# A change to a kernel

A Trainium2 kernel in raw Bass. Each change is traced through the code before it is run; then its result is given, and at the end why.

## The inputs

From the reference program:

~~~python
kernel_name = 'mk_decoder_postln_d2_seqx_r8_b21ea7'
~~~

The reference program's inputs, by name, type and shape:

~~~text
x: float32 [8, 128, 128]
ctx_1024: float32 [8, 128, 128]
fside_BxSxS2_0: float32 [8, 128, 128]
mask_BxSxS2_ik1: int32 [8, 128, 128]
L0_attn_Wq: float32 [128, 128]
L0_attn_bq: float32 [128]
L0_attn_Wk: float32 [128, 128]
L0_attn_bk: float32 [128]
L0_attn_Wv: float32 [128, 128]
L0_attn_bv: float32 [128]
L0_attn_Wo: float32 [128, 128]
L0_attn_bo: float32 [128]
L0_xattn_wq_k: float32 [128, 128]
L0_xattn_wq_b: float32 [128]
L0_xattn_wk_k: float32 [128, 128]
L0_xattn_wk_b: float32 [128]
L0_xattn_wv_k: float32 [128, 128]
L0_xattn_wv_b: float32 [128]
L0_xattn_wo_k: float32 [128, 128]
L0_xattn_wo_b: float32 [128]
L0_ffn_base_w: float32 [128, 128]
L0_ffn_base_b: float32 [128]
L0_ffn_lora_A: float32 [8, 128, 16]
L0_ffn_lora_B: float32 [8, 16, 128]
L0_ffn_router_w: float32 [8, 128]
L0_ffn_router_b: float32 [8]
L1_attn_W1: float32 [128, 128]
L1_attn_bias1: float32 [128]
L1_attn_W2: float32 [128, 128]
L1_attn_bias2: float32 [128]
L1_attn_memory_weights: float32 [41, 128]
L1_xattn_W_Q: float32 [16, 128, 8]
L1_xattn_W_K: float32 [16, 128, 8]
L1_xattn_W_V: float32 [16, 128, 8]
L1_xattn_g_w: float32 [128, 128]
L1_xattn_g_b: float32 [128]
L1_xattn_out_w: float32 [128, 128]
L1_xattn_out_b: float32 [128]
L1_ffn_w1_w: float32 [512, 128]
L1_ffn_w1_s: float32 [512]
L1_ffn_w2_w: float32 [512, 128]
L1_ffn_w2_s: float32 [512]
L1_ffn_h1_w: float32 [512, 512]
L1_ffn_h1_s: float32 [512]
L1_ffn_h2_w: float32 [512, 512]
L1_ffn_h2_s: float32 [512]
L1_ffn_w3_w: float32 [128, 512]
L1_ffn_w3_s: float32 [128]
~~~

## The kernel

This version passes the check below. Parts that the changes do not touch are left out, as marked.

~~~python
from contextlib import ExitStack
import math
import concourse.bass as bass
from concourse import mybir
from concourse.alu_op_type import AluOpType as ALU
F32 = mybir.dt.float32
BF16 = mybir.dt.bfloat16
I32 = mybir.dt.int32
ACT = mybir.ActivationFunctionType
AX = mybir.AxisListType
B, S, D = 8, 128, 128
H, DH = 16, 8
PAIRS = B // 2
HG = 4
COLG = 32
GROUPS = H // HG
UNITS = 2 * GROUPS
E_, R_ = 8, 16
TAPS = 40
PE_TAPS = 20
POOL_TAPS = 6
DVE_TAPS = TAPS - PE_TAPS - POOL_TAPS
PRODUCTS = 3
CHUNKS = 1
HID = 512
KT = HID // 128
EPS = 1e-5
SCALE = 1.0 / math.sqrt(DH)
MASK_DIAG, MASK_HI, MASK_LO = 64000.0, 15616.0, 9.0
A0, A1, RET = 0, 1, 2
CORE_STEPS = 3 * PAIRS
COLS = dict(bq0=0, bk0=1, bq1=2, bk1=3, bias1=4, gb=5, s1=6, s2=10, sh1=14, sh2=18, mw=22)
NCOLS = 22 + TAPS + 1
ROWS = dict(bv0=0, bo0=1, bv1=2, bo1=3, base_b=4, bias2=5, out_b=6, s3=7)
STEPS = [(A0, 0), (A0, 1), (A0, 2), (A1, 0), (A0, 3), (A1, 1), (A1, 2), (A1, 3), (RET, 0), (RET, 1), (RET, 2), (RET, 3)]
STEP_OF = {cp: k for k, cp in enumerate(STEPS)}
SOFTMAX_UNITS = 2 * PAIRS * UNITS
assert all((core == RET) == (k >= 2 * PAIRS) for k, (core, j) in enumerate(STEPS))
def unit(u):
    core, j = STEPS[u // UNITS]
    e, g = (u // GROUPS) % 2, u % GROUPS
    return core, 2 * j + e, g, e
def head_of(g, i):
    return HG * i + g
def seq_no(core, b):
    return 2 * STEP_OF[core, b // 2] + b % 2
PLACE = {
# ... lines 48 to 57 left out
    def put(slot, *item):
        at.setdefault((slot // UNITS, slot % UNITS), []).append(item)
    def norm(n, j, start):
        for kind in ("rstd", "apply", "xT"):
            put(start + PLACE[f"{kind}{n}"], kind, n, j)
# ... lines 63 to 118 left out
def ffn_parts(layer):
    return KT if layer == 0 else KT // 2
PROLOGUE = [("projK", 0, 0), ("bd", A0, 0), ("projQ0", 0), ("bd", A0, 1), ("projV", 0, 0),
            ("projK", 0, 1), ("bd", A0, 2), ("bd", A0, 3), ("projQ0", 1), ("projV", 0, 1)]
MISC_USES = dict(rT=1, y=1, xT=1, projQ1=1, projK=1, projV=1, projK4=2, projQ0=1, route=1, gatedT=1, experts=1,
                 projP=1, memY=1, projQ4=2, silu=1, center=1, spread=1, retY=1, ffY=1, taps=1)
TAPS_DONE = 2 * DVE_TAPS + CHUNKS
WALK_STEPS = CORE_STEPS + 5
def build(nc, t):
# ... lines 128 to 137 left out
    with ExitStack() as ctx:
        def sb(name, shape, dt=F32):
            return ctx.enter_context(nc.sbuf_tensor(name, shape, dt))
        def sem(name):
            return ctx.enter_context(nc.semaphore(name))
        X = sb("X", [128, B, D])
        XB = sb("XB", [128, B, D])
        Z = sb("Z", [128, B, D])
# ... lines 146 to 187 left out
        PADW = TAPS - 1 + S
# ... lines 189 to 229 left out
        ps = ctx.enter_context(nc.psum_tensor("ps", [128, 8, 512], F32))
# ... lines 231 to 289 left out
        def scores_ps(u):
            return ps[:, (0, 1, 3)[u % 3] if u < SOFTMAX_UNITS else (1, 0)[u % 2], :]
        def misc(item, n=0):
            at = misc_at[item] + n
            return misc_ps[at % 2], at % 2, at // 2
        def wait_misc(engine, item, n=0):
            _, i, before = misc(item, n)
            engine.wait_ge(misc_ready[i], before + 1)
        def bcast(ap, n):
            return ap.unsqueeze(1).broadcast_to([128, n, ap.shape[-1]])
        def inner(ap, n):
            return ap.unsqueeze(2).broadcast_to([128, ap.shape[-1], n])
        def col(name, n=0):
            return cols[:, COLS[name] + n:COLS[name] + n + 1]
        def row(name):
            return rows[:, ROWS[name], :]
        def pair(tensor, j):
            return tensor[:, 2 * S * j:2 * S * (j + 1)]
        def norm_no(n, j):
            return norm_at[(n, j)]
# ... lines 310 to 313 left out
        def xT_no(n, j):
            return [i[1:] for i in order if i[0] == "xT"].index((n, j))
        def split_taps(first, n, c):
            return range(first + n * c // CHUNKS, first + n * (c + 1) // CHUNKS)
        def walk():
            for k in range(WALK_STEPS):
                for v in range(UNITS):
                    yield k, v, schedule.get((k, v), [])
        LAST = UNITS * CORE_STEPS
# ... lines 323 to 384 left out
        def ffn_ps(item):
            return ps[:, ffn_at[ffn_no[item]], :]
        def hid_reader(item):
            j, layer, m = item
            return hid_ready[layer], ffn_parts(layer) * j + m + 1
# ... lines 390 to 395 left out
        def xb_before(n, j):
            return xb_at[(n, j)] + 1
        def norm_rstd(n, j, pool):
            m = n if n < 5 else 0
            pool.wait_ge(mv_ready, norm_no(n, j) + 1)
            pool.tensor_tensor(rstd[:, m, 2 * j:2 * j + 2], vpe[:, m, 2 * j:2 * j + 2], mhalf[:, :].broadcast_to([128, 2]),
                               ALU.pow).then_inc(pool_own, 1)
            pool.wait_ge(pool_own, norm_no(n, j) + 1)
            pool.tensor_tensor(nmr[:, m, 2 * j:2 * j + 2], nmean[:, m, 2 * j:2 * j + 2], rstd[:, m, 2 * j:2 * j + 2],
                               ALU.mult).then_inc(rstd_ready, 1)
        @block.sync
        def _(sp):
            for name, dst in (("w0", w0[:, :, :]), ("xT0", xT0[:, :]), ("cols", cols[:, :]), ("bfc", bfc[:, :, :]),
                              ("rows", rows[:, :, :]), ("ident", ident[:, :]), ("ctxT", ctxT[:, :]), ("w1", w1[:, :, :]),
                              ("X", X[:, :, :]), ("maskI", maskI[:, :, :]), ("gT", gT[:, :, :]), ("wr", wr[:, :, :]),
                              ("xpos", xpos[:, :, :])):
                sp.dma_start(dst, t[name]).then_inc(ld[name], 16)
            def spread_heads(core, j):
                sp.wait_ge(zeroed_bd[j], 1)
                if core == RET:
                    sp.wait_ge(q4_ready, j + 1)
                    src = q4T
                else:
                    sp.wait_ge(kT_ready[core], j // 2 + 1)
                    src = kT[:, core, :]
                if core > A0:
                    sp.wait_ge(scores, UNITS * (STEP_OF[core - 1, j] + 1))
                for place in range(H):
                    g, i = place // HG, place % HG
                    h = head_of(g, i)
                    p = slice(DH * h, DH * (h + 1))
                    s_ = (src[p, 2 * S * j:2 * S * (j + 1)]).rearrange("p (b s) -> p b s", b=2)
                    sp.dma_start(bd[p, 2 * j:2 * j + 2, place, :], s_).then_inc(bd_ready[j][g], 16)
            for item in PROLOGUE:
                if item[0] == "bd":
                    spread_heads(*item[1:])
            for name, dst in (("wm", wm[:, :]), ("rbr", rbr[:, :]), ("wf", wf[:, :, :]), ("causalT", causalT[:, :]),
                              ("mats", mats[:, :, :])):
                sp.dma_start(dst, t[name]).then_inc(ld[name], 16)
            for k, v, items in walk():
                for item in items:
                    if item[0] == "bd":
                        spread_heads(*item[1:])
                    if item[:2] == ("apply", 5):
                        j = item[2]
                        sp.wait_ge(x_ready, norm_no(5, j) + 1)
                        sp.dma_start(t["out"][:, 2 * j:2 * j + 2, :], X[:, 2 * j:2 * j + 2, :]).then_inc(out_done, 16)
                if (k, v) == (STEP_OF[A0, 3] + 1, 2):
                    for groups in bd_ready:
                        for n in groups:
                            sp.wait_ge(n, 16 * HG * 2)
                    sp.wait_ge(masks, 1)
                    sp.wait_ge(vals_ready[0], 2)
                    sp.wait_ge(statT_ready[0], 2)
                    sp.dma_start(wh[:, :, :, :], t["wh"]).then_inc(ld["wh"], 16)
                if (k, v) == (8, 2):
                    sp.wait_ge(wT, 16 * GROUPS)
                    sp.wait_ge(scores, 16 * GROUPS)
                    sp.dma_start(wi[:, :, :], t["wi"]).then_inc(ld["wi"], 16)
                    sp.dma_start(wo3[:, :, :], t["wo3"]).then_inc(ld["wo3"], 16)
            sp.wait_ge(out_done, 16 * PAIRS)
# ... lines 457 to 477 left out
            def bass_diag(flat):
                return bass.AP(flat.tensor, flat.offset, [list(flat.ap[0]), [GROUPS * COLG, HG], [COLG + DH, GROUPS], [1, DH]])
# ... lines 480 to 495 left out
                    if item[0] == "recip":
                        c, b = item[1:]
                        n = seq_no(c, b)
                        pool.wait_ge(recip_ready, n + 1)
                        if n >= 2:
                            core, b_, _, _ = unit(GROUPS * (n - 2))
                            wait_misc(pool, ("rT", core, b_))
                        pool.tensor_copy(rexp[:, b % 2, :, :], inner(recip[:, b % 2, :], DH)).then_inc(rexp_ready, 1)
                    if item[0] == "taps":
                        j, c = item[1:]
                        for i in split_taps(TAPS - POOL_TAPS, POOL_TAPS, c):
                            if i == TAPS - POOL_TAPS:
                                continue
                            n = i - (TAPS - POOL_TAPS) + POOL_TAPS * j
                            pool.wait_ge(products, n - j)
                            pool.wait_ge(pool_taps, n)
                            pool.tensor_tensor(memP[:, j % 2, :, :], memP[:, j % 2, :, :], prod[:, n % PRODUCTS, :, :],
                                               ALU.add).then_inc(pool_taps, 1)
                    if item[0] == "rstd":
                        norm_rstd(item[1], item[2], pool)
                    if item[0] == "apply" and item[1] in bias_of:
                        n, j = item[1:]
                        pool.wait_ge(x_ready, norm_no(n, j) + 1)
                        pool.tensor_tensor(XB[:, 2 * j:2 * j + 2, :], X[:, 2 * j:2 * j + 2, :], bcast(row(bias_of[n]), 2),
                                           ALU.add).then_inc(xb_ready, 1)
        @block.scalar
        def _(act):
            def ready(item, n=0):
                bank, i, before = misc(item, n)
                act.wait_ge(misc_ready[i], before + 1)
                return bank
            def exps(u):
                core, b, g, e = unit(u)
                act.wait_ge(negmax, u + 1)
                if u >= 3:
                    act.wait_ge(probsT, u - 2)
                for i in range(HG):
                    last = act.activation(probs[:, u % 3, S * i:S * (i + 1)], scores_ps(u)[:, S * i:S * (i + 1)], ACT.Exp,
                                          bias=nmax[:, u % UNITS, i:i + 1],
                                          accum_out=rowsum[:, e, head_of(g, i):head_of(g, i) + 1])
                last.then_inc(probs_ready, 1)
            def run(item):
                kind, arg = item[0], item[1:]
                if kind == "projK":
                    c, h = arg
                    bank = ready(item)
                    act.activation(kT[:, c, 512 * h:512 * (h + 1)], bank, ACT.Identity,
                                   bias=col("bk0" if c == 0 else "bk1")).then_inc(kT_ready[c], 1)
                elif kind == "projQ0":
                    h, = arg
                    bank = ready(item)
                    act.wait_ge(consts, 1)
                    act.activation(statT[:, 0, 512 * h:512 * (h + 1)], bank, ACT.Identity, bias=bqs[:, 0:1],
                                   scale=SCALE).then_inc(statT_ready[0], 1)
                elif kind == "projQ1":
                    j, = arg
                    bank = ready(item)
                    act.activation(pair(statT[:, 1, :], j), bank[:, 0:2 * S], ACT.Identity, bias=bqs[:, 1:2],
                                   scale=SCALE).then_inc(statT_ready[1], 1)
                elif kind == "rT":
                    c, b = arg
                    bank = ready(item)
                    n = seq_no(c, b)
                    if n >= 2:
                        act.wait_ge(out_taken, n - 1)
                    act.copy(rTs[:, b % 2, :], bank[:, 0:S]).then_inc(rTs_ready, 1)
                elif kind == "xT":
                    n, j = arg
                    bank = ready(item)
                    act.copy(xTs[:, n, :] if n < 4 else x5T[:, j, :], bank[:, 0:2 * S]).then_inc(xTs_ready, 1)
                elif kind == "apply":
                    n, j = arg
                    m = n if n < 5 else 0
                    act.wait_ge(rstd_ready, norm_no(n, j) + 1)
                    if n < 5:
                        act.wait_ge(xb_ready, xb_before(n, j))
                    for b in (2 * j, 2 * j + 1):
                        last = act.activation(X[:, b, :], Z[:, b, :], ACT.Identity, bias=nmr[:, m, b:b + 1],
                                              scale=rstd[:, m, b:b + 1])
                    last.then_inc(x_ready, 1)
                elif kind == "gate":
                    j, = arg
                    act.wait_ge(lsub_ready, j + 1)
                    act.activation(lexp[:, :, :], lsub[:, :, :], ACT.Exp).then_inc(lexp_ready, 1)
                elif kind == "gatedT":
                    j, = arg
                    bank = ready(item)
                    act.copy(gatedT[:, :], bank[:, 0:2 * S]).then_inc(gatedT_ready, 1)
                elif kind == "projP":
                    j, = arg
                    bank = ready(item)
                    act.wait_ge(pads, 1)
                    if j >= 2:
                        act.wait_ge(taps_done, TAPS_DONE * (j - 1))
                    for e in range(2):
                        last = act.activation(pPad[:, j % 2, e, TAPS - 1:PADW], bank[:, S * e:S * (e + 1)], ACT.Identity,
                                              bias=col("bias1"), accum_out=ptime[:, j % 2, e:e + 1])
                    last.then_inc(p_ready, 1)
                elif kind == "tapW":
                    h, = arg
                    act.wait_ge(ld["ident"], 16)
                    act.wait_ge(consts, 2)
                    for n in range(PE_TAPS * h // 2, PE_TAPS * (h + 1) // 2):
                        last = act.activation(tapW[:, n, :], ident[:, :], ACT.Copy, scale=mwd[:, DVE_TAPS + n:DVE_TAPS + n + 1])
                    last.then_inc(tapW_ready, 1)
                elif kind == "taps":
                    j, c = arg
                    for i in split_taps(TAPS - POOL_TAPS, POOL_TAPS, c):
                        n = i - (TAPS - POOL_TAPS) + POOL_TAPS * j
                        src = pPad[:, j % 2, :, TAPS - 1 - i:TAPS - 1 - i + S]
                        if i == TAPS - POOL_TAPS:
                            act.wait_ge(p_ready, j + 1)
                            act.wait_ge(consts, 2)
                            if j >= 2:
                                wait_misc(act, ("memY", j - 2))
                            if j >= 1:
                                act.wait_ge(pool_taps, n)
                            act.activation(memP[:, j % 2, :, :], src, ACT.Copy, scale=mwd[:, i:i + 1]).then_inc(pool_taps, 1)
                        else:
                            if n >= PRODUCTS:
                                act.wait_ge(pool_taps, n - PRODUCTS + 1)
                            act.activation(prod[:, n % PRODUCTS, :, :], src, ACT.Copy, scale=mwd[:, i:i + 1]).then_inc(products, 1)
                elif kind == "silu":
                    j, = arg
                    bank = ready(item)
                    act.activation(pair(silu, j), bank[:, 0:2 * S], ACT.Silu, bias=col("gb")).then_inc(silu_ready, 1)
                elif kind == "center":
                    j, = arg
                    bank = ready(item)
                    if j >= 2:
                        act.wait_ge(rg_ready, j - 1)
                    act.copy(cen[:, j % 2, :], bank[:, 0:2 * S]).then_inc(cen_ready, 1)
                elif kind == "spread":
                    j, = arg
                    bank = ready(item)
                    act.wait_ge(pads, 1)
                    if j >= 1:
                        act.wait_ge(rg_ready, j)
                    act.activation(sd[:, :], bank[:, 0:2 * S], ACT.Sqrt, bias=epsc[:, :]).then_inc(sd_ready, 1)
                elif kind == "ff":
                    j, layer, m = arg
                    act.wait_ge(hid_ps, ffn_no[arg] + 1)
                    if layer == 0:
                        if KT * j + m >= 2:
                            act.wait_ge(hid_ready[0], KT * j + m - 1)
                        else:
                            act.wait_ge(probsT, SOFTMAX_UNITS)
                        act.activation(gateA[:, m % 2, :], ffn_ps(arg)[:, 0:2 * S], ACT.Silu,
                                       scale=col("s1", m)).then_inc(gateA_ready, 1)
                    else:
                        if j >= 2 and m == 0:
                            if layer == 1:
                                act.wait_ge(hid_ps, ffn_no[(j - 2, 2, 1)] + 1)
                            else:
                                wait_misc(act, ("ffY", j - 2))
                        if j < 2:
                            act.wait_ge(scores, UNITS * (STEP_OF[RET, layer - 1] + 1))
                        for half in range(2):
                            last = act.activation(hid[layer][:, j % 2, 2 * m + half, :],
                                                  ffn_ps(arg)[:, 2 * S * half:2 * S * (half + 1)], ACT.Gelu,
                                                  scale=col("sh1" if layer == 1 else "sh2", 2 * m + half))
                        last.then_inc(hid_ready[layer], 1)
            act.memzero(vpad[:, :, :, :]).then_inc(zeroed_vpad, 1)
            act.wait_ge(ld["cols"], 16)
            for item in PROLOGUE:
                run(item)
            exps(0)
            exps(1)
            for k, v, items in walk():
                u = UNITS * k + v
                for item in items:
                    run(item)
                if u + 2 < SOFTMAX_UNITS:
                    exps(u + 2)
        @block.vector
        def _(dve):
            own = [0]
            z_count = [0]
            tap_count = [0]
            def link(ins):
                own[0] += 1
                ins.then_inc(dve_own, 1)
                dve.wait_ge(dve_own, own[0])
            def ready(item, n=0):
                bank, i, before = misc(item, n)
                dve.wait_ge(misc_ready[i], before + 1)
                return bank
            def row_max(u):
                dve.wait_ge(scores, u + 1)
                dve.tensor_reduce(nmax[:, u % UNITS, :], scores_ps(u).rearrange("p (h k) -> p h k", h=HG), AX.X,
                                  ALU.max, negate=True).then_inc(negmax, 1)
            def take_weights(u):
                core, b, _, _ = unit(u)
                dve.wait_ge(probsT, u + 1)
                if u >= 3:
                    dve.wait_ge(pv, u - 2)
                src = probsT_ps.rearrange("p (h q) -> p h q", h=HG)
                if core == A0:
                    dve.tensor_copy(weightsT[:, u % 3, :, :], src).then_inc(wT, 1)
                else:
                    if u == UNITS * STEP_OF[A1, 0]:
                        dve.wait_ge(ld["gT"], 16)
                    dve.tensor_tensor(weightsT[:, u % 3, :, :], src, bcast(gT[:, b, :], HG), ALU.mult).then_inc(wT, 1)
            def decay(u):
                g = u % GROUPS
                dve.wait_ge(scores, u + 1)
                if u == 16 * GROUPS:
                    dve.wait_ge(ld["causalT"], 16)
                dve.wait_ge(pv, u - 2)
                dve.tensor_tensor(weightsT[:, u % 3, :, :], scores_ps(u).rearrange("p (h q) -> p h q", h=HG),
                                  bcast(causalT[:, :], HG), ALU.mult).then_inc(wT, 1)
            def stats(n, sequences, last_op):
                m = n if n < 5 else 0
                z_count[0] += len(sequences)
                last_op.then_inc(z_ready, len(sequences))
                dve.wait_ge(z_ready, z_count[0])
                for b in sequences:
                    last = dve.bn_stats(st6[:, b % 2, :], Z[:, b, :])
                link(last)
                for b in sequences:
                    last = dve.bn_aggr(mv[:, m, b, :], st6[:, b % 2, :])
                link(last)
            def add_eps(n, j):
                m = n if n < 5 else 0
                dve.tensor_scalar(vpe[:, m, 2 * j:2 * j + 2], mv[:, m, 2 * j:2 * j + 2, 1], EPS, None, ALU.add)
                dve.tensor_scalar(nmean[:, m, 2 * j:2 * j + 2], mv[:, m, 2 * j:2 * j + 2, 0], -1.0, None, ALU.mult).then_inc(mv_ready, 1)
            def add_pair(n, j, bank):
                dve.wait_ge(xb_ready, xb_before(n, j))
                stats(n, (2 * j, 2 * j + 1), dve.tensor_tensor(
                    Z[:, 2 * j:2 * j + 2, :], bank[:, 0:2 * D].rearrange("p (e d) -> p e d", e=2),
                    XB[:, 2 * j:2 * j + 2, :], ALU.add))
            def run(item):
                kind, arg = item[0], item[1:]
                if kind == "projV":
                    c, h = arg
                    bank = ready(item)
                    src = bank.rearrange("p (b d) -> p b d", b=4)
                    dst = vals[:, c, 4 * h:4 * h + 4, :]
                    if c == RET:
                        ins = dve.tensor_copy(dst, src)
                    else:
                        dve.wait_ge(ld["rows"], 16)
                        ins = dve.tensor_tensor(dst, src, bcast(row("bv0" if c == 0 else "bv1"), 4), ALU.add)
                    ins.then_inc(vals_ready[c], 1)
                elif kind == "projK4":
                    h, = arg
                    dst = statT[:, 2, 512 * h:512 * (h + 1)].rearrange("p (b s) -> p b s", b=4)
                    dve.wait_ge(ld["xpos"], 16)
                    bank = ready(item)
                    dve.tensor_tensor(dst, bank.rearrange("p (b s) -> p b s", b=4), bcast(xpos[:, 2, :], 4), ALU.mult).then_inc(k4_cos, 1)
                    bank = ready(item, 1)
                    if h:
                        dve.wait_ge(statT_ready[2], h)
                    for i, tmp in enumerate((qa, qb)):
                        last = dve.tensor_tensor(tmp[:, :, :], bank[:, 2 * S * i:2 * S * (i + 1)].rearrange("p (b s) -> p b s", b=2),
                                                 bcast(xpos[:, 3, :], 2), ALU.mult)
                    last.then_inc(k4_sin, 1)
                    dve.wait_ge(k4_sin, h + 1)
                    for i, tmp in enumerate((qa, qb)):
                        last = dve.tensor_tensor(dst[:, 2 * i:2 * i + 2, :], dst[:, 2 * i:2 * i + 2, :], tmp[:, :, :], ALU.add)
                    last.then_inc(statT_ready[2], 1)
                elif kind == "recip":
                    c, b = arg
                    dve.wait_ge(probs_ready, GROUPS * (seq_no(c, b) + 1))
                    if seq_no(c, b) >= 2:
                        dve.wait_ge(rexp_ready, seq_no(c, b) - 1)
                    dve.reciprocal(recip[:, b % 2, :], rowsum[:, b % 2, :]).then_inc(recip_ready, 1)
                elif kind == "outT":
                    c, b = arg
                    n = seq_no(c, b)
                    dve.wait_ge(rTs_ready, n + 1)
                    dve.wait_ge(pv, GROUPS * (n + 1))
                    if n >= 2:
                        core, b_, _, _ = unit(GROUPS * (n - 2))
                        wait_misc(dve, ("y", core, b_))
                    dve.tensor_tensor(outT[:, b % 2, :], out_ps[b % 2], rTs[:, b % 2, :], ALU.mult).then_inc(out_taken, 1)
                elif kind == "y":
                    c, b = arg
                    bank = ready(item)
                    dve.wait_ge(xb_ready, xb_before(c, b // 2))
                    ins = dve.tensor_tensor(Z[:, b, :], bank[:, 0:D], XB[:, b, :], ALU.add)
                    stats(c, (b,), ins)
                elif kind == "rstd":
                    add_eps(*arg)
                elif kind == "route":
                    j, = arg
                    bank = ready(item)
                    dve.wait_ge(ld["rbr"], 16)
                    both = bank[:, 0:2 * (128 + E_)].rearrange("p (e n) -> p e n", e=2)
                    dve.tensor_tensor(lg[:, :, :], both[:, :, 128:], bcast(rbr[:, :], 2), ALU.add)
                    dve.tensor_copy(axs[:, :, :, :].rearrange("p a b c -> p a (b c)"), both[:, :, 0:128]).then_inc(routed, 1)
                    dve.wait_ge(routed, j + 1)
                    dve.max(top[:, 0, :], lg[:, 0, :])
                    link(dve.max(top[:, 1, :], lg[:, 1, :]))
                    dve.tensor_tensor(lsub[:, :, :], lg[:, :, :], inner(top[:, :, 0], E_), ALU.subtract).then_inc(lsub_ready, 1)
                    link(dve.tensor_tensor(keep[:, :, :], lg[:, :, :], inner(top[:, :, 1], E_), ALU.is_ge))
                elif kind == "gate":
                    j, = arg
                    dve.wait_ge(lexp_ready, j + 1)
                    link(dve.tensor_tensor(kept[:, :, :], keep[:, :, :], lexp[:, :, :], ALU.mult))
                    link(dve.tensor_reduce(esum[:, :], kept[:, :, :], AX.X, ALU.add))
                    link(dve.reciprocal(erec[:, :], esum[:, :]))
                    for e in range(2):
                        last = dve.tensor_scalar(wexp[:, e, :], kept[:, e, :], erec[:, e:e + 1], 2.0, ALU.mult, ALU.mult)
                    link(last)
                    for e in range(2):
                        last = dve.tensor_tensor(gated[:, e, :, :], axs[:, e, :, :], inner(wexp[:, e, :], R_), ALU.mult)
                    last.then_inc(gated_ready, 1)
                elif kind == "experts":
                    j, = arg
                    bank = ready(item)
                    add_pair(2, j, bank)
                elif kind == "taps":
                    j, c = arg
                    if c == 0:
                        dve.wait_ge(p_ready, j + 1)
                        if j == 0:
                            dve.wait_ge(consts, 2)
                        if j >= 2:
                            wait_misc(dve, ("memY", j - 2))
                        link(dve.tensor_scalar(pfar[:, j % 2, :], ptime[:, j % 2, :], col("mw"), None, ALU.mult))
                    else:
                        dve.wait_ge(taps_done, tap_count[0])
                    for i in split_taps(0, DVE_TAPS, c):
                        for e in range(2):
                            acc, src = mem[:, j % 2, e, :], pPad[:, j % 2, e, TAPS - 1 - i:TAPS - 1 - i + S]
                            if i == 0:
                                last = dve.tensor_scalar(acc, src, mwd[:, 0:1], pfar[:, j % 2, e:e + 1], ALU.mult, ALU.add)
                            else:
                                dve.wait_ge(taps_done, tap_count[0] - 1)
                                last = dve.scalar_tensor_tensor(acc, src, mwd[:, i:i + 1], acc, ALU.mult, ALU.add)
                            last.then_inc(taps_done, 1)
                            tap_count[0] += 1
                    bank = ready(item)
                    dve.wait_ge(taps_done, tap_count[0])
                    dve.tensor_tensor(mem[:, j % 2, :, :], mem[:, j % 2, :, :], bank[:, 0:2 * S].rearrange("p (e s) -> p e s", e=2),
                                      ALU.add).then_inc(taps_done, 1)
                    tap_count[0] += 1
                    if c == CHUNKS - 1:
                        assert tap_count[0] == TAPS_DONE * (j + 1)
                elif kind == "memY":
                    j, = arg
                    bank = ready(item)
                    add_pair(3, j, bank)
                elif kind == "projQ4":
                    j, = arg
                    bank = ready(item)
                    if j:
                        dve.wait_ge(q4_ready, j)
                    else:
                        dve.wait_ge(statT_ready[2], 2)
                    dve.tensor_tensor(qa[:, :, :], bank[:, 0:2 * S].rearrange("p (e s) -> p e s", e=2), bcast(xpos[:, 0, :], 2),
                                      ALU.mult).then_inc(q4_cos, 1)
                    bank = ready(item, 1)
                    dve.tensor_tensor(qb[:, :, :], bank[:, 0:2 * S].rearrange("p (e s) -> p e s", e=2),
                                      bcast(xpos[:, 1, :], 2), ALU.mult).then_inc(q4_sin, 1)
                    dve.wait_ge(q4_sin, j + 1)
                    dve.tensor_tensor(pair(q4T, j).rearrange("p (e s) -> p e s", e=2), qa[:, :, :], qb[:, :, :],
                                      ALU.add).then_inc(q4_ready, 1)
                elif kind == "grab":
                    b, = arg
                    n = 2 * B + b
                    dve.wait_ge(pv, GROUPS * (n + 1))
                    if b >= 4:
                        wait_misc(dve, ("center", b // 2 - 2))
                    dve.tensor_copy(ret[:, (b // 2) % 2, S * (b % 2):S * (b % 2 + 1)], out_ps[b % 2]).then_inc(out_taken, 1)
                elif kind == "center":
                    j, = arg
                    dve.wait_ge(cen_ready, j + 1)
                    if j >= 1:
                        wait_misc(dve, ("spread", j - 1))
                    dve.tensor_tensor(sq[:, :], cen[:, j % 2, :], cen[:, j % 2, :], ALU.mult).then_inc(sq_ready, 1)
                elif kind == "spread":
                    j, = arg
                    dve.wait_ge(sd_ready, j + 1)
                    link(dve.reciprocal(rsd[:, :], sd[:, :]))
                    link(dve.tensor_tensor(rg[:, :], cen[:, j % 2, :], rsd[:, :], ALU.mult))
                    dve.wait_ge(silu_ready, j + 1)
                    if j >= 1:
                        wait_misc(dve, ("retY", j - 1))
                    dve.tensor_tensor(rg2[:, :], rg[:, :], pair(silu, j), ALU.mult).then_inc(rg_ready, 1)
                elif kind == "ff" and arg[1] == 0:
                    j, _, m = arg
                    dve.wait_ge(hid_ps, ffn_no[arg] + 1)
                    dve.wait_ge(gateA_ready, KT * j + m + 1)
                    if m == 0 and j >= 2:
                        dve.wait_ge(hid_ps, ffn_no[(j - 2, 1, 1)] + 1)
                    elif m == 0 and j == 0:
                        dve.wait_ge(scores, UNITS * (STEP_OF[RET, 0] + 1))
                    dve.scalar_tensor_tensor(hid[0][:, j % 2, m, :], ffn_ps(arg)[:, 2 * S:4 * S], col("s2", m),
                                             gateA[:, m % 2, :], ALU.mult, ALU.mult).then_inc(hid_ready[0], 1)
                elif kind == "ffY":
                    j, = arg
                    bank = ready(item)
                    dve.tensor_tensor(ysc[:, :, :], bank[:, 0:2 * D].rearrange("p (e d) -> p e d", e=2),
                                      bcast(row("s3"), 2), ALU.mult).then_inc(y_free, 1)
                    dve.wait_ge(y_free, j + 1)
                    dve.wait_ge(x_ready, norm_no(4, j) + 1)
                    stats(5, (2 * j, 2 * j + 1), dve.tensor_tensor(Z[:, 2 * j:2 * j + 2, :], ysc[:, :, :],
                                                                   X[:, 2 * j:2 * j + 2, :], ALU.add))
                elif kind == "retY":
                    j, = arg
                    bank = ready(item)
                    add_pair(4, j, bank)
            for j in (0, 1):
                dve.memset(bd[:, 2 * j:2 * j + 2, :, :], 0.0).then_inc(zeroed_bd[j], 1)
            dve.wait_ge(ld["cols"], 16)
            dve.tensor_scalar(bqs[:, 0:1], col("bq0"), SCALE, None, ALU.mult)
            dve.tensor_scalar(bqs[:, 1:2], col("bq1"), SCALE, None, ALU.mult).then_inc(consts, 1)
            dve.tensor_scalar(mwd[:, :], cols[:, COLS["mw"] + 1:COLS["mw"] + 1 + TAPS], col("mw"), None,
                              ALU.subtract).then_inc(consts, 1)
            for item in PROLOGUE:
                run(item)
            row_max(0)
            row_max(1)
            for k, v, items in walk():
                u = UNITS * k + v
                if k == 0 and v == 1:
                    dve.wait_ge(ld["maskI"], 16)
                    dve.tensor_scalar(maskHi[:, :, :], maskI[:, :, :], -1.0, MASK_HI, ALU.add, ALU.mult)
                    dve.tensor_scalar(maskLo[:, :, :], maskI[:, :, :], -1.0, MASK_LO, ALU.add, ALU.mult).then_inc(masks, 1)
                if u < SOFTMAX_UNITS:
                    take_weights(u)
                for item in items:
                    run(item)
                if u + 2 < SOFTMAX_UNITS:
                    row_max(u + 2)
                elif SOFTMAX_UNITS <= u + 1 < LAST:
                    decay(u + 1)
        @block.tensor
        def _(pe):
            def use(item, n=0):
                bank, i, before = misc(item, n)
                if before:
                    pe.wait_ge(*reader[misc_at[item] + n - 2])
                return bank, misc_ready[i]
            def unit_scores(u):
                core, b, g, e = unit(u)
                n = u // GROUPS
                if 3 <= u < SOFTMAX_UNITS:
                    pe.wait_ge(probs_ready, u - 2)
                elif SOFTMAX_UNITS <= u < SOFTMAX_UNITS + 2:
                    pe.wait_ge(probs_ready, SOFTMAX_UNITS)
                elif u > SOFTMAX_UNITS:
                    pe.wait_ge(wT, u - 1)
                if g == 0:
                    pe.wait_ge(stat_ready, n + 1)
                if e == 0:
                    pe.wait_ge(bd_ready[b // 2][g], 16 * HG * (core + 1))
                out = scores_ps(u)
                if core == A0:
                    if u == 0:
                        pe.wait_ge(ld["bfc"], 16)
                    pe.matmul(out, bfc[:, 0, :], bcast(bfc[:, 1, :], HG), start=True, stop=False)
                elif core == A1:
                    if u == UNITS * STEP_OF[A1, 0]:
                        pe.wait_ge(masks, 1)
                    pe.matmul(out, bfc[:, 2, :], bcast(maskHi[:, b, :], HG), start=True, stop=False)
                    pe.matmul(out, bfc[:, 2, :], bcast(maskLo[:, b, :], HG), start=False, stop=False)
                pe.matmul(out, stat[:, e, :], bd[:, b, HG * g:HG * (g + 1), :].rearrange("p h s -> p (h s)"),
                          start=(core == RET), stop=True).then_inc(scores, 1)
            def unit_transposes(u):
                pe.wait_ge(probs_ready, u + 1)
                if u >= 1:
                    pe.wait_ge(wT, u)
                for i in range(HG):
                    last = pe.transpose(probsT_ps[:, S * i:S * (i + 1)], probs[:, u % 3, S * i:S * (i + 1)], ident[:, :])
                last.then_inc(probsT, 1)
            def unit_pv(u):
                n, g, e = u // GROUPS, u % GROUPS, (u // GROUPS) % 2
                pe.wait_ge(wT, u + 1)
                if g == 0:
                    pe.wait_ge(vpad_ready, n + 1)
                    if n >= 2:
                        pe.wait_ge(out_taken, n - 1)
                for i in range(HG):
                    block = slice(COLG * i, COLG * (i + 1))
                    last = pe.matmul(out_ps[e][block, :], vpad[:, e, head_of(g, i), :], weightsT[:, u % 3, i, :],
                                     start=(g == 0), stop=(g == GROUPS - 1), tile_position=(0, COLG * i))
                last.then_inc(pv, 1)
            def run(item):
                kind, arg = item[0], item[1:]
                if kind in ("projK", "projQ0", "projV"):
                    c, h = arg if kind != "projQ0" else (0, *arg)
                    src = xT0 if c == 0 else ctxT
                    pe.wait_ge(ld["xT0" if c == 0 else "ctxT"], 16)
                    pe.wait_ge(ld[("w0", "w1", "wr")[c]], 16)
                    w = (w0, w1, wr)[c]
                    bank, rd = use(item)
                    if kind == "projV":
                        for b in range(4 * h, 4 * h + 4):
                            last = pe.matmul(bank[:, D * (b % 4):D * (b % 4 + 1)], src[:, S * b:S * (b + 1)],
                                             w[:, 2 if c != RET else 4, :], start=True, stop=True)
                    else:
                        last = pe.matmul(bank, w[:, 1 if kind == "projQ0" else 0, :], src[:, 512 * h:512 * (h + 1)],
                                         start=True, stop=True)
                    last.then_inc(rd, 1)
                elif kind == "projK4":
                    h, = arg
                    for n in range(2):
                        bank, rd = use(item, n)
                        pe.wait_ge(ld["wr"], 16)
                        pe.matmul(bank, wr[:, 2 + n, :], ctxT[:, 512 * h:512 * (h + 1)], start=True, stop=True).then_inc(rd, 1)
                elif kind == "projQ1":
                    j, = arg
                    bank, rd = use(item)
                    pe.wait_ge(xTs_ready, xT_no(0, j) + 1)
                    pe.matmul(bank[:, 0:2 * S], w1[:, 1, :], xTs[:, 0, :], start=True, stop=True).then_inc(rd, 1)
                elif kind == "rT":
                    c, b = arg
                    bank, rd = use(item)
                    pe.wait_ge(rexp_ready, seq_no(c, b) + 1)
                    pe.transpose(bank[:, 0:S], rexp[:, b % 2, :, :].rearrange("p h d -> p (h d)"), ident[:, :]).then_inc(rd, 1)
                elif kind == "y":
                    c, b = arg
                    bank, rd = use(item)
                    pe.wait_ge(out_taken, seq_no(c, b) + 1)
                    pe.matmul(bank[:, 0:D], outT[:, b % 2, :], (w0, w1)[c][:, 3, :], start=True, stop=True).then_inc(rd, 1)
                elif kind == "xT":
                    n, j = arg
                    bank, rd = use(item)
                    pe.wait_ge(x_ready, norm_no(n, j) + 1)
                    for e in range(2):
                        last = pe.transpose(bank[:, S * e:S * (e + 1)], X[:, 2 * j + e, :], ident[:, :])
                    last.then_inc(rd, 1)
                elif kind == "route":
                    j, = arg
                    bank, rd = use(item)
                    pe.wait_ge(ld["wm"], 16)
                    pe.wait_ge(xTs_ready, xT_no(1, j) + 1)
                    N = 128 + E_
                    for e in range(2):
                        last = pe.matmul(bank[:, N * e:N * (e + 1)], xTs[:, 1, S * e:S * (e + 1)], wm[:, 256:256 + N],
                                         start=True, stop=True)
                    last.then_inc(rd, 1)
                elif kind == "gatedT":
                    j, = arg
                    bank, rd = use(item)
                    pe.wait_ge(gated_ready, j + 1)
                    for e in range(2):
                        last = pe.transpose(bank[:, S * e:S * (e + 1)], gated[:, e, :, :].rearrange("p a b -> p (a b)"), ident[:, :])
                    last.then_inc(rd, 1)
                elif kind == "experts":
                    j, = arg
                    bank, rd = use(item)
                    pe.wait_ge(gatedT_ready, j + 1)
                    for e in range(2):
                        pe.matmul(bank[:, D * e:D * (e + 1)], xTs[:, 1, S * e:S * (e + 1)], wm[:, 0:128], start=True, stop=False)
                        last = pe.matmul(bank[:, D * e:D * (e + 1)], gatedT[:, S * e:S * (e + 1)], wm[:, 128:256],
                                         start=False, stop=True)
                    last.then_inc(rd, 1)
                elif kind == "projP":
                    j, = arg
                    bank, rd = use(item)
                    pe.wait_ge(ld["wf"], 16)
                    pe.wait_ge(xTs_ready, xT_no(2, j) + 1)
                    pe.matmul(bank[:, 0:2 * S], wf[:, 0, :], xTs[:, 2, :], start=True, stop=True).then_inc(rd, 1)
                elif kind == "taps":
                    j, c = arg
                    if c == 0:
                        pe.wait_ge(tapW_ready, 2)
                        pe.wait_ge(p_ready, j + 1)
                    bank, rd = use(item)
                    chunk = split_taps(DVE_TAPS, PE_TAPS, c)
                    for i in split_taps(DVE_TAPS, PE_TAPS, c):
                        last = pe.matmul(bank[:, 0:2 * S], tapW[:, i - DVE_TAPS, :],
                                         pPad[:, j % 2, :, TAPS - 1 - i:TAPS - 1 - i + S],
                                         start=(i == chunk[0]), stop=(i == chunk[-1]))
                    last.then_inc(rd, 1)
                elif kind == "memY":
                    j, = arg
                    bank, rd = use(item)
                    pe.wait_ge(taps_done, TAPS_DONE * (j + 1))
                    pe.wait_ge(pool_taps, POOL_TAPS * (j + 1))
                    for e in range(2):
                        pe.matmul(bank[:, D * e:D * (e + 1)], mem[:, j % 2, e, :], wf[:, 1, :], start=True, stop=False)
                        last = pe.matmul(bank[:, D * e:D * (e + 1)], memP[:, j % 2, e, :], wf[:, 1, :], start=False, stop=True)
                    last.then_inc(rd, 1)
                elif kind == "projQ4":
                    j, = arg
                    for n in range(2):
                        bank, rd = use(item, n)
                        pe.wait_ge(xTs_ready, xT_no(3, j) + 1)
                        pe.matmul(bank[:, 0:2 * S], wr[:, n, :], xTs[:, 3, :], start=True, stop=True).then_inc(rd, 1)
                elif kind == "silu":
                    j, = arg
                    bank, rd = use(item)
                    pe.matmul(bank[:, 0:2 * S], wr[:, 5, :], xTs[:, 3, :], start=True, stop=True).then_inc(rd, 1)
                elif kind == "center":
                    j, = arg
                    bank, rd = use(item)
                    pe.wait_ge(ld["mats"], 16)
                    pe.wait_ge(out_taken, 2 * B + 2 * j + 2)
                    pe.matmul(bank[:, 0:2 * S], mats[:, 1, :], ret[:, j % 2, :], start=True, stop=True).then_inc(rd, 1)
                elif kind == "spread":
                    j, = arg
                    bank, rd = use(item)
                    pe.wait_ge(sq_ready, j + 1)
                    pe.matmul(bank[:, 0:2 * S], mats[:, 0, :], sq[:, :], start=True, stop=True).then_inc(rd, 1)
# ... lines 1095 to 1101 left out
                elif kind == "ff":
# ... lines 1103 to 1108 left out
                    elif ffn_at[n] in (2, 3):
                        pe.wait_ge(wT, SOFTMAX_UNITS)
                    elif ffn_at[n] in (0, 1):
                        pe.wait_ge(wT, LAST)
                    else:
                        pe.wait_ge(out_taken, 3 * B)
# ... lines 1115 to 1146 left out
            for k, v, items in walk():
                u = UNITS * k + v
                if u + 2 < SOFTMAX_UNITS:
                    unit_scores(u + 2)
                elif SOFTMAX_UNITS <= u + 1 < LAST:
                    unit_scores(u + 1)
                if u < SOFTMAX_UNITS:
                    unit_transposes(u)
                if 1 <= u <= LAST:
                    unit_pv(u - 1)
                for item in items:
                    run(item)
_IN = {"float32": F32, "bfloat16": BF16, "int32": I32}
def shape_constants():
# ... lines 1161 to 1174 left out
    sign = np.tile(np.array([-1, 1], f), half)
# ... lines 1176 to 1179 left out
    xpos = np.stack([np.tile(a.T, (H, 1)) for a in tables], 1)
# ... lines 1181 to 1187 left out
    def blocks(w):
        return w.reshape(-1, 128, w.shape[-1]).transpose(1, 0, 2)
    def heads(w):
        return w.transpose(1, 0, 2).reshape(D, D)
    def swapped(w):
        return w.reshape(D, -1, 2)[:, :, ::-1].reshape(D, D)
# ... lines 1194 to 1220 left out
def kernel(**inputs):
    import numpy as np
    import concourse.bacc as bacc
    from concourse.bass_utils import run_bass_kernel_spmd
    nc = bacc.Bacc("TRN2", target_bir_lowering=False, num_devices=1)
    arrays = lay_out({name: np.asarray(a) for name, a in inputs.items()}) | shape_constants()
    t = {name: nc.dram_tensor(f"in_{name}", a.shape, _IN[a.dtype.name], kind="ExternalInput").ap()
         for name, a in arrays.items()}
    t["out"] = nc.dram_tensor("out", (128, B, D), F32, kind="ExternalOutput").ap()
    build(nc, t)
    r = run_bass_kernel_spmd(nc, [{f"in_{name}": a for name, a in arrays.items()}], core_ids=[0])
    return np.ascontiguousarray(r.results[0]["out"].transpose(1, 0, 2))
~~~

## The check

Each version is built for the chip and then run in the instruction-level simulator with its race detector on. The run must end, and the outputs must be finite and agree with the reference within bounds. A version can fail by a data race, a semaphore race, a deadlock, NaN or inf, wrong values, a read of memory that it has not written, or a refusal by the build. The simulator fills memory that was never written with NaN and refuses most reads of bytes that still belong to an earlier tile.

## Change 1, to the kernel above

~~~diff
--- before.py
+++ after.py
@@ -663,10 +663,10 @@
             exps(1)
             for k, v, items in walk():
                 u = UNITS * k + v
+                if u + 2 < SOFTMAX_UNITS:
+                    exps(u + 2)
                 for item in items:
                     run(item)
-                if u + 2 < SOFTMAX_UNITS:
-                    exps(u + 2)
         @block.vector
         def _(dve):
             own = [0]
@@ -914,14 +914,16 @@
                     dve.wait_ge(ld["maskI"], 16)
                     dve.tensor_scalar(maskHi[:, :, :], maskI[:, :, :], -1.0, MASK_HI, ALU.add, ALU.mult)
                     dve.tensor_scalar(maskLo[:, :, :], maskI[:, :, :], -1.0, MASK_LO, ALU.add, ALU.mult).then_inc(masks, 1)
-                if u < SOFTMAX_UNITS:
+                if SOFTMAX_UNITS <= u + 1 < LAST:
+                    if u + 1 == SOFTMAX_UNITS:
+                        take_weights(u)
+                    decay(u + 1)
+                if u < SOFTMAX_UNITS - 1:
                     take_weights(u)
                 for item in items:
                     run(item)
                 if u + 2 < SOFTMAX_UNITS:
                     row_max(u + 2)
-                elif SOFTMAX_UNITS <= u + 1 < LAST:
-                    decay(u + 1)
         @block.tensor
         def _(pe):
             def use(item, n=0):
~~~

### Trace

1. Hunk 1 (ACT walk): `exps(u + 2)` moves from after the slot's `run(item)` loop to before it. It touches `probs`, `rowsum`, `nmax`, the score banks, and semaphores `negmax`, `probsT`, `probs_ready`. Hunk 2 (DVE walk): `decay(u + 1)` moves from after the items to before them, and at u = 63 `take_weights(63)` runs just ahead of it. The later `take_weights` is limited to u < 63. Touched: `weightsT`, `wT`, `scores`, `pv`. `row_max(u + 2)` stays after the DVE items.

2. Constants: UNITS = 8, GROUPS = 4, PAIRS = 4, so SOFTMAX_UNITS = 64 and LAST = 96. `exps(u + 2)` runs for u = 0..61 and `decay(u + 1)` for u = 63..94.

3. Hunk 2, order of `wT`. At u = 62, `take_weights(62)` runs. At u = 63, `take_weights(63)` gives `wT` 64, then `decay(64)` gives 65. At u = 64 only `decay(65)` runs. Each unit is produced once and in ascending order, so the counts that PE waits on keep their meaning.

4. Hunk 2, can `decay` now wait for something behind it? `decay(64)` at slot 63 needs `scores` at 65, from `unit_scores(64)` at the top of PE's slot 63, and `pv` at 62, from `unit_pv(61)` in PE's slot 62. Both sit ahead of PE's slot 63 items. For a middle trip u = 79, `decay(80)` needs `scores` 81, at the head of PE's slot 79, and `pv` 78, from slot 78. For the last, u = 94, `decay(95)` needs `scores` 96 and `pv` 93. From u = 65 on, PE waits in `unit_scores(u + 1)` for `wT` at u, given by the earlier `decay(u - 1)`. The slot in `weightsT[:, u % 3, :, :]` is freed by `dve.wait_ge(pv, u - 2)`. Nothing here depends on DVE's slot-u items, since PE itself stands ahead of its own slot-u items; the hunk closes.

5. Hunk 1, first trip. At u = 0 ACT calls `exps(2)`, which begins with `act.wait_ge(negmax, u + 1)`, here `negmax` at 3. The third increment is `row_max(2)`, on DVE after `for item in items: run(item)` of slot 0. ACT's slot-0 items now stand behind all DVE slot-0 items. Generally: ACT items of slot u wait for `negmax` u + 3, and so for every DVE item of slot u. Does any DVE item wait for an ACT item of the same slot?

6. The `gate` item is such a case. Both engines read the same tuple from the same `schedule.get((k, v), [])`. ACT does `act.activation(lexp[:, :, :], ..., ACT.Exp).then_inc(lexp_ready, 1)`. DVE, in the same slot, begins with `dve.wait_ge(lexp_ready, j + 1)`. In the kernel before the change ACT ran its items first, so this passed. Now ACT holds at `negmax` u + 3 before it reaches `gate`; DVE holds at `lexp_ready` before it reaches `row_max(u + 2)`. Neither has another supplier: `lexp_ready` comes only from ACT's `gate`, `negmax` only from `row_max`. An engine's stream does not skip a wait.

7. Does a `gate` fall at u <= 61? make_schedule is left out, so the exact slot is not shown. The printed lines bound it: `unit_scores(64)`, at the head of PE's slot 63, waits `bd_ready` for RET pair 0, which SP fills after `q4_ready` 1. That needs `projQ4` of pair 0, on PE by slot 62, after `xT` 3, `memY`, `taps`, `projP`, `xT` 2, `experts`, `gatedT` and so `gate` 0. A whole chain of ten or more items with two norms would have to crowd into slot 62 for `gate` 0 to escape. A1 pair 0 is step 3, ended near u = 32, and `PLACE` spreads the norm parts over slots. `gate` 0 is therefore almost surely well below u = 62.

8. Other same-slot pairs: `outT` waits `rTs_ready` from an `rT` item whose slot is unseen. `center`, `spread` and layer-0 `ff` also read ACT results of the same tuple, but they follow retention work, past u = 61, where `exps` no longer runs. The projections read PE through `misc_ready` and close.

9. Data hazards of the earlier `exps`: `probs[:, u % 3]` is guarded by `probsT` at u - 2, and `nmax` is read after `negmax`. No race is added there.

10. Forecast: hunk 2 holds, while hunk 1 makes a cycle at the first `gate` slot, ACT on `negmax` and DVE on `lexp_ready`. PE, Pool and SP then stall behind them. The run should stop in a deadlock; the one open point is the unseen slot of `gate` 0.

Verdict before the run: it deadlocks (chance of passing: 4 in 100).

### Result

The version deadlocked.

~~~text
DeadlockException: Deadlock detected!
simulate(): machine quiescent with 5 timeline(s) still parked — deadlock:
  Core 0: PE waits for ACT, ACT waits for DVE, DVE waits for PE.
  Core 0: PE is stuck at I-3204 (EventSemaphore, just before kernel.py:1000): rTs_ready (Sem138) is 2 and must be >= 3. ACT I-821 (TensorCopy, kernel.py:561) would add 1, but comes 6 instructions after I-814, where ACT is stuck; 13 more instructions would add to it.
  Core 0: ACT is stuck at I-814 (EventSemaphore, just before kernel.py:533): negmax (Sem129) is 13 and must be >= 14. DVE I-1688 (TensorReduce, kernel.py:685) would add 1, but comes 5 instructions after I-1681, where DVE is stuck; 50 more instructions would add to it.
  Core 0: DVE is stuck at I-1681 (EventSemaphore, just before kernel.py:750): misc_ready0 (Sem140) is 9 and must be >= 10. PE I-3205 (Matmult, kernel.py:1000) would add 1, but comes 1 instruction after I-3204, where PE is stuck; 52 more instructions would add to it.
  Core 0: SP is stuck at I-164 (DMACopy, kernel.py:428): scores (Sem128) is 14 and must be >= 16. PE I-3208 (Matmult, kernel.py:957) would add 1, but comes 3 instructions after I-3204, where PE is stuck; 81 more instructions would add to it.
  Core 0: PL is stuck at I-377 (EventSemaphore, just before kernel.py:477): pv (Sem133) is 11 and must be >= 12. PE I-3219 (Matmult, kernel.py:975) would add 1, but comes 12 instructions after I-3204, where PE is stuck; 84 more instructions would add to it.
~~~

## Trying a fix

Step 5's ordering is the root, but the cycle closes through PE, not `gate`. Line 533 is `exps(13)` of slot 11: ACT needs `negmax` 14 and has 13. That count comes from `row_max(13)`, which DVE issues after its slot-11 items. DVE stands in `projK4` at `ready(item, 1)`, needing `misc_ready0` 10. PE line 1000 would give it, but `use(item, 1)` first waits for the bank's last reader, `rTs_ready` 3: the `rT` copy that ACT now holds behind `exps(13)`. The moved `exps(u + 2)` set this off. A repair that keeps `exps(u + 2)` ahead of ACT's items must put `negmax` u + 3 ahead of everything that may need an ACT item of slot u. Moving `row_max(u + 2)` before the DVE items does that for `projK4` and `gate` alike, and keeps both moves of the change.

~~~diff
--- before.py
+++ after.py
@@ -921,8 +921,8 @@
                 if u < SOFTMAX_UNITS - 1:
                     take_weights(u)
+                if u + 2 < SOFTMAX_UNITS:
+                    row_max(u + 2)
                 for item in items:
                     run(item)
-                if u + 2 < SOFTMAX_UNITS:
-                    row_max(u + 2)
         @block.tensor
         def _(pe):
~~~

`row_max(u + 2)` needs `unit_scores(u + 2)`, and `take_weights(u)` needs `unit_transposes(u)`; both precede PE's slot-u items, so ACT reaches its items without them. The risk is `rowsum`: `row_max(4n)` must still follow `recip` of sequence n - 2 on DVE. Sequence 2's `rT` lies by slot 11, while `row_max(16)` lies in slot 14, so that order likely holds. Pool's left-out placement of the `stat_ready` work is the other unknown. A pass is likely. Chance of passing: 87 in 100.

The patched version passed the check.

The run confirms the patched version in the simulator; it was not run on a chip. The patch cures the fault and keeps both moves. It puts `row_max(u + 2)` ahead of DVE's slot items, which already stood behind `scores` u + 3: `take_weights(u)` waits for `probsT` u + 1, which PE gives after `unit_scores(u + 2)`. The forecast's "must still follow `recip`" is too strong: ACT's `rT` copy of sequence n - 2 ahead of `exps(4n)` would also protect `rowsum`. That forecast guessed at left-out scheduling. No run tested the `decay` move alone.

## Why change 1 failed

The deciding rule comes from the code and message: an engine does not pass its own unmet wait, and a PSUM bank's next use on PE waits for the engine that last reads it. Before the change ACT ran its items ahead of `exps`, so the copy freed the bank and DVE reached `row_max`.

A chip would hang too, since the Trainium skill's debugging page lists an unsatisfiable set of semaphore waits as a cause of hangs.

The trace in hindsight. The forecast of a deadlock was right, but the reported cycle differs from the one named. Step 5 decided it, then asked only about direct ACT-to-DVE waits.

Step 8 is false: "The projections read PE through `misc_ready` and close." PE's `projK4` first waits in `use` for ACT's `rT` copy.

Step 10 is false on "at the first `gate` slot, ACT on `negmax` and DVE on `lexp_ready`": the run stopped in `projK4`. It is false too that PE only stalls behind ACT and DVE, since PE is a link of the reported cycle, and that the slot of `gate` 0 was the one open point.

Step 7 rested on the left-out schedule. The `gate` cycle was not run to; the patched version lacks it, because there `row_max(u + 2)` precedes DVE's items.

To carry over. When a wait is moved ahead of an engine's item loop, follow every item it now delays through the other engines, including the waits by which PE reuses a PSUM bank, and check that none is needed before the count that the moved wait asks for.
